# A change to a kernel

A Trainium2 kernel in Tile for eight cores. Each change is traced through the code before it is run; then its result is given, and at the end why.

## The inputs

From the reference program:

~~~python
kernel_name = 'mk_cond_resid_d4_seqx_r2_4bebe5'
~~~

The reference program's inputs, by name, type and shape, before any split over the cores:

~~~text
x: bfloat16 [32, 128, 2048]
cond_128: bfloat16 [32, 128]
fside_S_0: bfloat16 [128]
L0_cond_W0: bfloat16 [128, 128]
L0_cond_b0: bfloat16 [128]
L0_cond_W1: bfloat16 [128, 128]
L0_cond_b1: bfloat16 [128]
L0_cond_W2: bfloat16 [128, 8]
L0_cond_b2: bfloat16 [8]
L0_cond_weight: bfloat16 [8, 128, 128, 1]
L0_cond_bias_k: bfloat16 [8, 128]
L1_cond_weight: bfloat16 [128, 32, 9]
L1_cond_c_weight: bfloat16 [128, 128]
L2_cond_W0: bfloat16 [128, 128]
L2_cond_b0: bfloat16 [128]
L2_cond_W1: bfloat16 [128, 128]
L2_cond_b1: bfloat16 [128]
L2_cond_W2: bfloat16 [128, 8]
L2_cond_b2: bfloat16 [8]
L2_cond_weight: bfloat16 [8, 128, 128, 1]
L2_cond_bias_k: bfloat16 [8, 128]
L3_cond_W0: bfloat16 [128, 128]
L3_cond_b0: bfloat16 [128]
L3_cond_W1: bfloat16 [128, 128]
L3_cond_b1: bfloat16 [128]
L3_cond_W2: bfloat16 [128, 8]
L3_cond_b2: bfloat16 [8]
L3_cond_weight: bfloat16 [8, 128, 128, 1]
L3_cond_bias_k: bfloat16 [8, 128]
~~~

## The kernel

This version passes the check below.

~~~python
from concourse import mybir, bass
from concourse.libnrt import PhysicalAddress, get_dma_mask_from_physical, logical_to_physical_core_id
from concourse.masks import make_identity
BF = mybir.dt.bfloat16
F32 = mybir.dt.float32
ACT = mybir.ActivationFunctionType
ALU = mybir.AluOpType
AX = mybir.AxisListType
ET = mybir.EngineType
NB = 4
H = 2048
X0 = 272
X1 = 1040
CH = [(0, 256), (256, 256), (512, 512), (1024, 512), (1536, 512)]
ROUNDS = [(0, 0, 256), (0, 256, 256), (0, 512, 512), (0, 1024, 512), (0, 1536, 512),
          (1, 0, 512), (1, 512, 512), (1, 1024, 1024),
          (2, 0, 1024), (2, 1024, 1024), (3, 0, 1024), (3, 1024, 1024)]
ENGINES_TO_RANK0 = 3 * 16 + 4 * 8
NETS = {0: "L0", 2: "L2", 3: "L3"}
def input_shard_spec():
    return {
        "x": (("core_a", "core_b", "hbm"), None, None),
        "cond_128": (("core_a", "core_b", "hbm"), None),
    }
def kernel(tc, ins, outs):
    nc = tc.nc
    x, out = ins["x"], outs[0]
    V, S, T, G = nc.vector, nc.scalar, nc.tensor, nc.gpsimd
    with (
        tc.sbuf_pool(name="sbuf", bufs=1) as P,
        tc.sbuf_pool(name="work", bufs=3) as W,
        tc.psum_pool(name="ps", bufs=8) as PS,
        nc.allow_non_contiguous_dma(reason="a transposed 4 x 128 load and columns"),
        tc.manual_schedule(engines={ET.PE, ET.Activation, ET.DVE, ET.Pool, ET.SP}),
    ):
        recv = [P.tile([128, 7, n], BF, name=f"recv{i}") for i, (_, _, n) in enumerate(ROUNDS)]
        mine = [P.tile([128, H], BF, name=f"mine{b}") for b in range(NB)]
        def bank(name, dtype=F32):
            return PS.tile([128, 512 if dtype == F32 else 1024], dtype, name=name, tag="p")
        zero = P.tile([128, 512], BF, name="zero")
        V.memset(zero[:], 0.0)
        ident = P.tile([128, 128], BF, name="ident")
        dummy = P.tile([128, 1], BF, name="dummy")
        S.activation(dummy[:], zero[:, 0:1], ACT.Gelu)
        onesK = P.tile([128, 128], BF, name="onesK")
        V.memset(onesK[:], 1.0 / 256)
        xt = P.tile([128, NB, H + 2], BF, name="xt")
        V.memset(xt[:, :, 0:1], 0.0)
        V.memset(xt[:, :, H + 1 : H + 2], 0.0)
        Z = P.tile([128, NB, 2, H + 8], BF, name="Z")
        V.memset(Z[:, :, :, 0:4], 0.0)
        V.memset(Z[:, :, :, H + 3 : H + 8], 0.0)
        wd = P.tile([128, 10, 2, 32], BF, name="wd")
        V.memset(wd[:, 9, :, :], 0.0)
        E2 = P.tile([128, NB, 136], BF, name="E2")
        V.memset(E2[:], 0.0)
        bk = {g: P.tile([128, 128], BF, name=f"bk_{g}") for g in NETS}
        for g in NETS:
            V.memset(bk[g][:], 0.0)
        mask16 = P.tile([128, 16], BF, name="mask16")
        mask64 = P.tile([128, 128], BF, name="mask64")
        V.memset(mask64[:, 64:128], 0.0)
        gm = P.tile([128, 2], F32, name="gm")
        def load(eng, name, shape, src):
            t = P.tile(shape, BF, name=name)
            eng.dma_start(out=t[:], in_=src)
            return t
        col = lambda k: ins[k][:].unsqueeze(1)
        wview = lambda n: ins[f"{n}_cond_weight"][:, :, :, :].rearrange("k (h l) i one -> (k h) (l i one)", l=8)
        w0, w1, w2, b0, b1, b2, wt = ({} for _ in range(7))
        def lw0(e, g): w0[g] = load(e, f"w0_{g}", [128, 128], ins[f"{NETS[g]}_cond_W0"][:, :])
        def lw1(e, g): w1[g] = load(e, f"w1_{g}", [128, 128], ins[f"{NETS[g]}_cond_W1"][:, :])
        def lw2(e, g): w2[g] = load(e, f"w2_{g}", [128, 8], ins[f"{NETS[g]}_cond_W2"][:, :])
        def lb0(e, g): b0[g] = load(e, f"b0_{g}", [128, 1], col(f"{NETS[g]}_cond_b0"))
        def lb1(e, g): b1[g] = load(e, f"b1_{g}", [128, 1], col(f"{NETS[g]}_cond_b1"))
        def lb2(e, g): b2[g] = load(e, f"b2_{g}", [128, 8], ins[f"{NETS[g]}_cond_b2"][:].unsqueeze(0).broadcast_to([128, 8]))
        def lwt(e, g): wt[g] = load(e, f"wt_{g}", [128, 1024], wview(NETS[g]))
        def lbk(e, g): e.dma_start(out=bk[g][:].rearrange("(k h) c -> k h c", h=16)[:, 0, :], in_=ins[f"{NETS[g]}_cond_bias_k"][:, :])
        Y = nc.sync
        condT = load(Y, "condT", [128, NB], ins["cond_128"][:, :].rearrange("b d -> d b"))
        lw0(Y, 0)
        lw1(Y, 0)
        lw2(Y, 0)
        lb2(Y, 0)
        lw0(Y, 2)
        lw0(Y, 3)
        lwt(Y, 0)
        lw1(Y, 2)
        lw1(Y, 3)
        wn = load(Y, "wn", [128, 288], ins["L1_cond_weight"][:, :, :].rearrange("o i t -> o (i t)"))
        lw2(Y, 2)
        lw2(Y, 3)
        Y.dma_start(out=xt[:, 0, 1 : 1 + X0], in_=x[0][:, 0:X0])
        lwt(Y, 3)
        lwt(Y, 2)
        Y.dma_start(out=xt[:, 0, 1 + X0 : 1 + X1], in_=x[0][:, X0:X1])
        lbk(Y, 2)
        lbk(Y, 3)
        Y.dma_start(out=xt[:, 0, 1 + X1 : 1 + H], in_=x[0][:, X1:H])
        Y.dma_start(out=xt[:, 1, 1 : 1 + H], in_=x[1])
        Y.dma_start(out=xt[:, 2:4, 1 : 1 + H], in_=x[2:4, :, :].rearrange("b c h -> c b h"))
        lb0(G, 0)
        lb1(G, 0)
        G.affine_select(out=ident[:], in_=zero[:, 0:128], compare_op=ALU.not_equal, fill=1.0, base=0, pattern=[[-1, 128]],
                        channel_multiplier=1)
        lb0(G, 2)
        lb0(G, 3)
        lb1(G, 2)
        lb1(G, 3)
        lb2(G, 2)
        lb2(G, 3)
        lbk(G, 0)
        cwn = load(G, "cwn", [128, 128], ins["L1_cond_c_weight"][:, :])
        fs = load(G, "fs", [128, 1], col("fside_S_0"))
        maskk = P.tile([128, 8], F32, name="maskk")
        with nc.allow_low_precision(reason="sums of one 1 and zeros"):
            V.tensor_reduce(out=maskk[:], in_=ident[:].rearrange("p (k j) -> p k j", j=16), axis=AX.X, op=ALU.add)
            V.tensor_reduce(out=mask16[:], in_=ident[:].rearrange("p (k j) -> p j k", j=16), axis=AX.X, op=ALU.add)
            V.tensor_reduce(out=mask64[:, 0:64], in_=ident[:].rearrange("p (k j) -> p j k", j=64), axis=AX.X, op=ALU.add)
        V.tensor_reduce(out=gm[:], in_=maskk[:].rearrange("p (a g j) -> p g a j", g=2, j=2), axis=AX.XY, op=ALU.add)
        w2h = {g: P.tile([128, 8], BF, name=f"w2h{g}") for g in NETS}
        def prep_w(g):
            V.tensor_scalar(out=w2h[g][:], in0=w2[g][:], scalar1=0.5, scalar2=None, op0=ALU.mult)
        def fill(k, n=128):
            for _ in range(k):
                T.matmul(junk[:, 0:n], lhsT=zero[:, 0:128], rhs=zero[:, 0:n], start=True, stop=True)
        def mm_h(ps, ws, g, rhs):
            T.matmul(ps, lhsT=ws[g][:], rhs=rhs, start=True, stop=True)
        def mm_lg(lg, g, h2, bs):
            n = len(bs)
            for i, b in enumerate(bs):
                T.matmul(lg[:, i, :], lhsT=h2[:, b : b + 1].broadcast_to([128, 128]), rhs=w2h[g][:], start=i == 0, stop=False)
            T.matmul(lg, lhsT=onesK[:], rhs=b2[g][:].unsqueeze(1).broadcast_to([128, n, 8]), start=False, stop=True)
        def soft_max(lg, n, tag):
            mx = P.tile([128, n], F32, name=f"mx{tag}")
            V.reduce_max(out=mx[:], in_=lg, axis=AX.X)
            return mx
        def soft_tanh(lg, mx, n, tag):
            th = P.tile([128, n, 8], F32, name=f"th{tag}")
            if n <= 2:
                for i in range(n):
                    S.activation(th[:, i, :], lg[:, i, :], ACT.Tanh, scale=-1.0, bias=mx[:, i : i + 1])
            else:
                V.tensor_tensor(out=th[:], in0=lg, in1=mx[:].unsqueeze(2).broadcast_to([128, n, 8]), op=ALU.subtract)
                S.activation(th[:], th[:], ACT.Tanh, scale=-1.0)
            return th
        def soft_r(th, n, tag):
            rr = P.tile([128, n, 8], F32, name=f"rr{tag}")
            V.tensor_scalar(out=rr[:], in0=th[:], scalar1=1.0, scalar2=None, op0=ALU.add)
            V.reciprocal(out=rr[:], in_=rr[:])
            return rr
        def soft_own(rr, n, tag):
            own = P.tile([128, n], F32, name=f"own{tag}")
            tmp = P.tile([128, n, 8], F32, name=f"tmp{tag}")
            if n <= 2:
                for i in range(n):
                    V.scalar_tensor_tensor(out=tmp[:, i, :], in0=rr[:, i, :], scalar=-0.5, in1=maskk[:], op0=ALU.add, op1=ALU.mult,
                                           accum_out=own[:, i : i + 1])
            else:
                V.scalar_tensor_tensor(out=tmp[:], in0=rr[:], scalar=-0.5, in1=maskk[:].unsqueeze(1).broadcast_to([128, n, 8]),
                                       op0=ALU.add, op1=ALU.mult)
                V.reduce_sum(out=own[:], in_=tmp[:], axis=AX.X)
            return own
        def soft_sum(rr, n, tag):
            rs = P.tile([128, n], F32, name=f"rs{tag}")
            V.reduce_sum(out=rs[:], in_=rr[:], axis=AX.X)
            V.tensor_scalar(out=rs[:], in0=rs[:], scalar1=-4.0, scalar2=None, op0=ALU.add)
            V.reciprocal(out=rs[:], in_=rs[:])
            return rs
        def spread(dst, own, n):
            if n == 1:
                V.tensor_scalar(out=dst[:, 0, :], in0=mask16[:], scalar1=own, scalar2=None, op0=ALU.mult)
            else:
                V.tensor_tensor(out=dst, in0=own.unsqueeze(2).broadcast_to([128, n, 16]),
                                in1=mask16[:].unsqueeze(1).broadcast_to([128, n, 16]), op=ALU.mult)
        view8 = lambda t, n: t[:, 0 : 8 * n].rearrange("p (b k) -> p b k", k=8)
        E2v = E2[:, :, 7:135].rearrange("p b (j e) -> p b j e", e=8)[:, :, :, 0]
        L0 = P.tile([128, NB, 16], BF, name="L0")
        L3 = P.tile([128, NB, 16], BF, name="L3")
        BT = P.tile([128, NB, 128], BF, name="BT")
        c0 = P.tile([128, 2, NB], F32, name="c0")
        cw = P.tile([128, 5, 128], BF, name="cw")
        cwc = P.tile([128, 128], BF, name="cwc")
        cb = P.tile([128, NB], F32, name="cb")
        A2 = P.tile([128, NB, 128], BF, name="A2")
        A3T = P.tile([128, NB, 128], BF, name="A3T")
        MT = P.tile([128, NB, 128], BF, name="MT")
        a2 = P.tile([128, NB], BF, name="a2")
        a3 = P.tile([128, NB], F32, name="a3")
        d = P.tile([128, NB], F32, name="d")
        h1 = {g: P.tile([128, NB], BF, name=f"h1_{g}") for g in NETS}
        h2 = {g: P.tile([128, NB], BF, name=f"h2_{g}") for g in NETS}
        def agg_t(dst, g, rhs):
            for l in range(8):
                T.matmul(dst[..., l], lhsT=wt[g][:, 128 * l : 128 * l + 128], rhs=rhs, start=True, stop=True)
        def agg_n(dst, b):
            for l in range(8):
                T.matmul(dst, lhsT=E2[:, b, 7 - l : 135 - l], rhs=wt[2][:, 128 * l : 128 * l + 128], start=(l == 0), stop=(l == 7))
        def plus_i(dst, src, r):
            V.scalar_tensor_tensor(out=dst, in0=src, scalar=r, in1=ident[:], op0=ALU.mult, op1=ALU.add)
        STEPS = [(b, j) for b in range(NB) for j in range(len(CH))]
        zps, yps, y1s, ops = {}, {}, {}, {}
        def span(i):
            b, j = STEPS[i]
            h0, n = CH[j]
            lo = 3 if j == 0 else h0 + 8
            hi = H + 4 if j == len(CH) - 1 else h0 + n + 8
            return b, j, h0, n, lo, hi
        def s1(i):
            if i >= len(STEPS):
                return
            b, j, h0, n, lo, hi = span(i)
            zp = zps[i] = [bank("zp0"), bank("zp1")]
            for q in range(2):
                for s in range(2):
                    T.matmul(zp[q][64 * s : 64 * s + 64, 0 : hi - lo], lhsT=BT[:, b, 64 * q : 64 * q + 64],
                             rhs=xt[:, b, lo - 3 + s : hi - 3 + s], start=True, stop=True)
        def addb(eng, dst, src, bias):
            if eng is S:
                S.activation(dst, src, ACT.Identity, bias=bias)
            else:
                V.tensor_scalar(out=dst, in0=src, scalar1=bias, scalar2=None, op0=ALU.add)
        def zev(i, engs):
            if i >= len(STEPS):
                return
            b, j, h0, n, lo, hi = span(i)
            zp = zps[i]
            for q in range(2):
                addb(engs[q], Z[:, b, q, lo:hi], zp[q][:, 0 : hi - lo], c0[:, q, b : b + 1])
            if j == 0:
                if b == 0:
                    G.memset(Z[0:64, b, :, 3:4], 0.0)
                else:
                    S.activation(Z[0:64, b, :, 3:4], zero[0:64, 0:2].unsqueeze(2), ACT.Copy)
            if j == len(CH) - 1:
                S.activation(Z[64:128, b, :, H + 3 : H + 4], zero[64:128, 0:2].unsqueeze(2), ACT.Copy)
        def conv(i):
            b, j, h0, n, lo, hi = span(i)
            yp = yps[i] = bank("yp")
            for p in range(5):
                for q in range(2):
                    T.matmul(yp[64 * q : 64 * q + 64, 0:n], lhsT=cw[:, p, 64 * q : 64 * q + 64],
                             rhs=Z[:, b, q, h0 + 2 * p : h0 + 2 * p + n], start=(p == 0), stop=(p == 4))
        def halves(engs, n):
            return [(engs[0], 0, n)] if len(engs) == 1 else [(engs[0], 0, n // 2), (engs[1], n // 2, n)]
        def y1ev(i, engs):
            b, j, h0, n, lo, hi = span(i)
            y1 = y1s[i] = W.tile([128, 512], BF, name="y1")
            for e, u, v in halves(engs, n):
                addb(e, y1[:, u:v], yps[i][:, u:v], cb[:, b : b + 1])
        def s3(i):
            if i < 0:
                return
            b, j, h0, n, lo, hi = span(i)
            op = ops[i] = bank("op")
            for q in range(2):
                T.matmul(op[64 * q : 64 * q + 64, 0:n], lhsT=MT[:, b, 64 * q : 64 * q + 64], rhs=y1s[i][:, 0:n], start=True, stop=True)
        def oev(i, engs):
            if i < 0:
                return
            b, j, h0, n, lo, hi = span(i)
            for e, u, v in halves(engs, n):
                addb(e, mine[b][:, h0 + u : h0 + v], ops[i][:, u:v], d[:, b : b + 1])
        ALL = [0, 1, 2, 3]
        junk = bank("junk")
        fill(5, 512)
        sa = bank("sa")
        mm_h(sa[:, 0:4], w0, 0, condT[:])
        S.activation(h1[0][:], sa[:, 0:4], ACT.Gelu, bias=b0[0][:])
        fill(3)
        mm_h(sa[:, 4:8], w1, 0, h1[0][:])
        S.activation(h2[0][:], sa[:, 4:8], ACT.Gelu, bias=b1[0][:])
        prep_w(0)
        fill(3)
        la = bank("la")
        lg0 = view8(la, 4)
        mm_lg(lg0, 0, h2[0], ALL)
        mx0 = soft_max(lg0, NB, "0")
        th0 = soft_tanh(lg0, mx0, NB, "0")
        fill(9)
        rr0 = soft_r(th0, NB, "0")
        own0 = soft_own(rr0, NB, "0")
        spread(L0[:], own0[:], NB)
        rs0 = soft_sum(rr0, NB, "0")
        sb, sc = bank("sb"), bank("sc")
        for g, t in ((2, sb), (3, sc)):
            mm_h(t[:, 0:4], w0, g, condT[:])
            S.activation(h1[g][:], t[:, 0:4], ACT.Gelu, bias=b0[g][:])
        for g, t in ((2, sb), (3, sc)):
            mm_h(t[:, 4:8], w1, g, h1[g][:])
            S.activation(h2[g][:], t[:, 4:8], ACT.Gelu, bias=b1[g][:])
        ap0 = bank("ap0")
        agg_t(ap0[:].rearrange("p (b h l) -> p b h l", b=NB, l=8), 0, L0[:])
        def make_bt(b):
            plus_i(BT[:, b, :], ap0[:, 128 * b : 128 * b + 128], rs0[:, b : b + 1])
        prep_w(2)
        prep_w(3)
        make_bt(0)
        fill(12)
        wn3 = wn[:].rearrange("o (i t) -> o t i", t=9)
        S.activation(wd[:, 0:9, 0, :], wn3, ACT.Copy, scale=gm[:, 0:1])
        S.activation(wd[:, 0:9, 1, :], wn3, ACT.Copy, scale=gm[:, 1:2])
        lb0_, lbr = bank("lb0"), bank("lbr")
        lgb, lgbr = view8(lb0_, 2), view8(lbr, 6)
        mm_lg(lgb[:, 0:1, :], 2, h2[2], [0])
        mm_lg(lgb[:, 1:2, :], 3, h2[3], [0])
        mxb = soft_max(lgb, 2, "b")
        thb = soft_tanh(lgb, mxb, 2, "b")
        cpb = sa[:, 16:24].rearrange("p (q b) -> p q b", q=2)
        for q in range(2):
            for s in range(2):
                T.matmul(cpb[64 * s : 64 * s + 64, q, :], lhsT=bk[0][:, 64 * q : 64 * q + 64], rhs=L0[:, :, 0], start=True, stop=True)
        V.tensor_tensor(out=c0[:], in0=cpb, in1=rs0[:].unsqueeze(1).broadcast_to([128, 2, NB]), op=ALU.mult)
        tps = [bank("tpa"), bank("tpb")]
        for p in range(5):
            t = tps[p // 3][:, 128 * (p % 3) : 128 * (p % 3) + 128]
            T.matmul(t, lhsT=wd[:, 2 * p : 2 * p + 2, :, :].rearrange("o s g i -> o (s g i)"), rhs=ident[:], start=True, stop=p != 2)
            if p == 2:
                T.matmul(t, lhsT=mask64[:], rhs=ident[:], start=False, stop=True)
        rrb = soft_r(thb, 2, "b")
        S.activation(cw[:, 0:3, :], tps[0][:, 0:384].rearrange("p (t o) -> p t o", o=128), ACT.Copy)
        S.activation(cw[:, 3:5, :], tps[1][:, 0:256].rearrange("p (t o) -> p t o", o=128), ACT.Copy)
        s1(0)
        tq = bank("tq", BF)
        T.transpose(tq[:, 0:128], cwn[:], ident[:])
        fill(4)
        ownb = soft_own(rrb, 2, "b")
        spread(L3[:, 0:1, :], ownb[:, 1:2], 1)
        spread(E2v[:, 0:1, :], ownb[:, 0:1], 1)
        zev(0, (S, S))
        V.tensor_copy(out=cwc[:], in_=tq[:, 0:128])
        rsb = soft_sum(rrb, 2, "b")
        pa, pb, pc = bank("pa"), bank("pb"), bank("pc")
        agg_t(pb[:, 0:128].rearrange("p (h l) -> p h l", l=8), 3, L3[:, 0, :])
        plus_i(A3T[:, 0, :], pb[:, 0:128], rsb[:, 1:2])
        agg_n(pa[:, 0:128], 0)
        plus_i(A2[:, 0, :], pa[:, 0:128], rsb[:, 0:1])
        T.matmul(sa[:, 24:28], lhsT=cwc[:], rhs=condT[:], start=True, stop=True)
        S.activation(cb[:], sa[:, 24:28], ACT.Identity, bias=fs[:])
        conv(0)
        T.matmul(pc[:, 0:1], lhsT=bk[2][:], rhs=E2[:, 0:1, 7], start=True, stop=True)
        T.matmul(pc[:, 1:2], lhsT=bk[3][:], rhs=L3[:, 0:1, 0], start=True, stop=True)
        T.matmul(pa[:, 128:256], lhsT=A2[:, 0, :], rhs=A3T[:, 0, :], start=True, stop=True)
        y1ev(0, (V,))
        S.activation(MT[:, 0, :], pa[:, 128:256], ACT.Copy)
        V.tensor_tensor(out=a2[:, 0:1], in0=pc[:, 0:1], in1=rsb[:, 0:1], op=ALU.mult)
        V.tensor_tensor(out=a3[:, 0:1], in0=pc[:, 1:2], in1=rsb[:, 1:2], op=ALU.mult)
        s1(1)
        zev(1, (S, S))
        T.matmul(pc[:, 8:9], lhsT=A3T[:, 0, :], rhs=a2[:, 0:1], start=True, stop=True)
        V.tensor_tensor(out=d[:, 0:1], in0=pc[:, 8:9], in1=a3[:, 0:1], op=ALU.add)
        s3(0)
        oev(0, (V,))
        def rest():
            mx = soft_max(lgbr, 6, "br")
            yield
            th = soft_tanh(lgbr, mx, 6, "br")
            yield
            rr = P.tile([128, 6, 8], F32, name="rrbr")
            V.tensor_scalar(out=rr[:], in0=th[:], scalar1=1.0, scalar2=None, op0=ALU.add)
            yield
            V.reciprocal(out=rr[:], in_=rr[:])
            yield
            r = P.tile([128, 6], F32, name="rsbr")
            V.reduce_sum(out=r[:], in_=rr[:], axis=AX.X)
            own = soft_own(rr, 6, "br")
            yield
            V.tensor_scalar(out=r[:], in0=r[:], scalar1=-4.0, scalar2=None, op0=ALU.add)
            spread(E2v[:, 1:4, :], own[:, 0:3], 3)
            spread(L3[:, 1:4, :], own[:, 3:6], 3)
            V.reciprocal(out=r[:], in_=r[:])
            yield
            p3 = bank("a3r")
            agg_t(p3[:, 0:384].rearrange("p (b h l) -> p b h l", b=3, l=8), 3, L3[:, 1:4, :])
            T.matmul(p3[:, 384:387], lhsT=bk[2][:], rhs=E2[:, 1:4, 7], start=True, stop=True)
            T.matmul(p3[:, 392:395], lhsT=bk[3][:], rhs=L3[:, 1:4, 0], start=True, stop=True)
            yield
            V.tensor_tensor(out=a2[:, 1:4], in0=p3[:, 384:387], in1=r[:, 0:3], op=ALU.mult)
            V.tensor_tensor(out=a3[:, 1:4], in0=p3[:, 392:395], in1=r[:, 3:6], op=ALU.mult)
            plus_i(A3T[:, 1, :], p3[:, 0:128], r[:, 3:4])
            yield
            plus_i(A3T[:, 2, :], p3[:, 128:256], r[:, 4:5])
            plus_i(A3T[:, 3, :], p3[:, 256:384], r[:, 5:6])
            yield
            p2 = bank("a2r")
            for b in range(1, NB):
                agg_n(p2[:, 128 * b - 128 : 128 * b], b)
            yield
            plus_i(A2[:, 1, :], p2[:, 0:128], r[:, 0:1])
            yield
            plus_i(A2[:, 2, :], p2[:, 128:256], r[:, 1:2])
            plus_i(A2[:, 3, :], p2[:, 256:384], r[:, 2:3])
            yield
            p = bank("mtr")
            for b in range(1, NB):
                T.matmul(p[:, 128 * b - 128 : 128 * b], lhsT=A2[:, b, :], rhs=A3T[:, b, :], start=True, stop=True)
                T.matmul(p[:, 384 + b : 385 + b], lhsT=A3T[:, b, :], rhs=a2[:, b : b + 1], start=True, stop=True)
            S.activation(MT[:, 1:NB, :], p[:, 0:384].rearrange("p (b o) -> p b o", b=3), ACT.Copy)
            V.tensor_tensor(out=d[:, 1:4], in0=p[:, 385:388], in1=a3[:, 1:4], op=ALU.add)
        bg = rest()
        more = lambda k=1: [next(bg, None) for _ in range(k)]
        N = len(STEPS)
        conv(1)
        s1(2)
        y1ev(1, (S,))
        zev(2, (S, V))
        mm_lg(lgbr[:, 0:3, :], 2, h2[2], [1, 2, 3])
        mm_lg(lgbr[:, 3:6, :], 3, h2[3], [1, 2, 3])
        s3(1)
        oev(1, (V,))
        s1(3)
        zev(3, (S, S))
        more(2)
        for i in range(2, N):
            conv(i)
            y1ev(i, (V,))
            more()
            if i > 2:
                s3(i - 1)
                oev(i - 1, (V,))
            if i == 2:
                make_bt(1)
                more()
            if i in (4, 5):
                make_bt(i - 2)
            more()
            s1(i + 2)
            zev(i + 2, (S, S))
            more(2 if i == 5 else 1)
        s3(N - 1)
        oev(N - 1, (V,))
        outv = out[:, :, :].rearrange("(r b) p n -> b p r n", b=NB)
        with tc.collective(
            replica_groups=[list(range(8))], shared_outs=[t[:] for t in recv], sems=len(ROUNDS)
        ) as cc:
            for arm in tc.SwitchCoreId([ET.Pool, ET.SP], n=512):
                rank = arm.logical % 8
                if rank == 0:
                    cc.wait_entry_barrier(synchronizes=[recv[0][:]])
                    for i, (b, h0, n) in enumerate(ROUNDS):
                        nc.sync.dma_start(out=out[b][:, h0 : h0 + n], in_=mine[b][:, h0 : h0 + n])
                        cc.wait_inc(cc.sems[i], ENGINES_TO_RANK0, acquire=[recv[i][:]])
                        nc.sync.dma_start(out=outv[b][:, 1:8, h0 : h0 + n], in_=recv[i][:])
                else:
                    dst = logical_to_physical_core_id(arm.logical - rank, arm.node_id_4 & 1, trn_type="TRN2")
                    mask = get_dma_mask_from_physical(arm.pa.phys, dst)
                    assert bin(mask).count("1") == (16 if rank < 4 else 8), (rank, mask)
                    for i, (b, h0, n) in enumerate(ROUNDS):
                        cc.remote_dma(
                            recv[i][:, rank - 1, :], mine[b][:, h0 : h0 + n], remote_sem=cc.sems[i],
                            pid=PhysicalAddress.from_phys(dst).pnc, routing_id=arm.pa.rid, dma_engine_mask=mask,
                        )
~~~

## The check

Each version is built for the chip and then run in the instruction-level simulator with its race detector on. The run must end, and the outputs must be finite and agree with the reference within bounds. A version can fail by a data race, a semaphore race, a deadlock, NaN or inf, wrong values, a read of memory that it has not written, or a refusal by the build. The simulator fills memory that was never written with NaN and refuses most reads of bytes that still belong to an earlier tile. Tile gives a tile its slot at its first write; tiles of one tag take their slots in the order in which the code first writes them, while other ready work may be reordered; a deadlock over slots is found when the kernel is built.

## Change 1, to the kernel above

~~~diff
--- before.py
+++ after.py
@@ -1,4 +1,5 @@
-from concourse import mybir, bass
+from contextlib import ExitStack
+from concourse import mybir
 from concourse.libnrt import PhysicalAddress, get_dma_mask_from_physical, logical_to_physical_core_id
 from concourse.masks import make_identity
 BF = mybir.dt.bfloat16
@@ -11,10 +12,11 @@
 H = 2048
 X0 = 272
 X1 = 1040
-CH = [(0, 256), (256, 256), (512, 512), (1024, 512), (1536, 512)]
-ROUNDS = [(0, 0, 256), (0, 256, 256), (0, 512, 512), (0, 1024, 512), (0, 1536, 512),
-          (1, 0, 512), (1, 512, 512), (1, 1024, 1024),
-          (2, 0, 1024), (2, 1024, 1024), (3, 0, 1024), (3, 1024, 1024)]
+CH = [[256, 256, 256, 256, 512, 512]] + 3 * [[256, 512, 512, 512, 256]]
+STEPS = [(b, sum(c[:j]), n, j == 0, j == len(c) - 1) for b, c in enumerate(CH) for j, n in enumerate(c)]
+ROUNDS = [(0, 0, 256), (0, 256, 256), (0, 512, 256), (0, 768, 256), (0, 1024, 512), (0, 1536, 512),
+          (1, 0, 768), (1, 768, 512), (1, 1280, 768),
+          (2, 0, 1280), (2, 1280, 768), (3, 0, 1280), (3, 1280, 768)]
 ENGINES_TO_RANK0 = 3 * 16 + 4 * 8
 NETS = {0: "L0", 2: "L2", 3: "L3"}
 def input_shard_spec():
@@ -31,6 +33,7 @@
         tc.sbuf_pool(name="work", bufs=3) as W,
         tc.psum_pool(name="ps", bufs=8) as PS,
         nc.allow_non_contiguous_dma(reason="a transposed 4 x 128 load and columns"),
+        ExitStack() as stack,
         tc.manual_schedule(engines={ET.PE, ET.Activation, ET.DVE, ET.Pool, ET.SP}),
     ):
         recv = [P.tile([128, 7, n], BF, name=f"recv{i}") for i, (_, _, n) in enumerate(ROUNDS)]
@@ -118,6 +121,7 @@
             V.tensor_reduce(out=mask16[:], in_=ident[:].rearrange("p (k j) -> p j k", j=16), axis=AX.X, op=ALU.add)
             V.tensor_reduce(out=mask64[:, 0:64], in_=ident[:].rearrange("p (k j) -> p j k", j=64), axis=AX.X, op=ALU.add)
         V.tensor_reduce(out=gm[:], in_=maskk[:].rearrange("p (a g j) -> p g a j", g=2, j=2), axis=AX.XY, op=ALU.add)
+        cc = stack.enter_context(tc.collective(replica_groups=[list(range(8))], shared_outs=[t[:] for t in recv], sems=len(ROUNDS)))
         w2h = {g: P.tile([128, 8], BF, name=f"w2h{g}") for g in NETS}
         def prep_w(g):
             V.tensor_scalar(out=w2h[g][:], in0=w2[g][:], scalar1=0.5, scalar2=None, op0=ALU.mult)
@@ -198,18 +202,14 @@
                 T.matmul(dst, lhsT=E2[:, b, 7 - l : 135 - l], rhs=wt[2][:, 128 * l : 128 * l + 128], start=(l == 0), stop=(l == 7))
         def plus_i(dst, src, r):
             V.scalar_tensor_tensor(out=dst, in0=src, scalar=r, in1=ident[:], op0=ALU.mult, op1=ALU.add)
-        STEPS = [(b, j) for b in range(NB) for j in range(len(CH))]
         zps, yps, y1s, ops = {}, {}, {}, {}
         def span(i):
-            b, j = STEPS[i]
-            h0, n = CH[j]
-            lo = 3 if j == 0 else h0 + 8
-            hi = H + 4 if j == len(CH) - 1 else h0 + n + 8
-            return b, j, h0, n, lo, hi
+            b, h0, n, first, last = STEPS[i]
+            return b, h0, n, 3 if first else h0 + 8, H + 4 if last else h0 + n + 8
         def s1(i):
             if i >= len(STEPS):
                 return
-            b, j, h0, n, lo, hi = span(i)
+            b, h0, n, lo, hi = span(i)
             zp = zps[i] = [bank("zp0"), bank("zp1")]
             for q in range(2):
                 for s in range(2):
@@ -223,19 +223,19 @@
         def zev(i, engs):
             if i >= len(STEPS):
                 return
-            b, j, h0, n, lo, hi = span(i)
+            b, h0, n, lo, hi = span(i)
             zp = zps[i]
             for q in range(2):
                 addb(engs[q], Z[:, b, q, lo:hi], zp[q][:, 0 : hi - lo], c0[:, q, b : b + 1])
-            if j == 0:
+            if lo == 3:
                 if b == 0:
                     G.memset(Z[0:64, b, :, 3:4], 0.0)
                 else:
                     S.activation(Z[0:64, b, :, 3:4], zero[0:64, 0:2].unsqueeze(2), ACT.Copy)
-            if j == len(CH) - 1:
+            if hi == H + 4:
                 S.activation(Z[64:128, b, :, H + 3 : H + 4], zero[64:128, 0:2].unsqueeze(2), ACT.Copy)
         def conv(i):
-            b, j, h0, n, lo, hi = span(i)
+            b, h0, n, lo, hi = span(i)
             yp = yps[i] = bank("yp")
             for p in range(5):
                 for q in range(2):
@@ -244,21 +244,21 @@
         def halves(engs, n):
             return [(engs[0], 0, n)] if len(engs) == 1 else [(engs[0], 0, n // 2), (engs[1], n // 2, n)]
         def y1ev(i, engs):
-            b, j, h0, n, lo, hi = span(i)
+            b, h0, n, lo, hi = span(i)
             y1 = y1s[i] = W.tile([128, 512], BF, name="y1")
             for e, u, v in halves(engs, n):
                 addb(e, y1[:, u:v], yps[i][:, u:v], cb[:, b : b + 1])
         def s3(i):
             if i < 0:
                 return
-            b, j, h0, n, lo, hi = span(i)
+            b, h0, n, lo, hi = span(i)
             op = ops[i] = bank("op")
             for q in range(2):
                 T.matmul(op[64 * q : 64 * q + 64, 0:n], lhsT=MT[:, b, 64 * q : 64 * q + 64], rhs=y1s[i][:, 0:n], start=True, stop=True)
         def oev(i, engs):
             if i < 0:
                 return
-            b, j, h0, n, lo, hi = span(i)
+            b, h0, n, lo, hi = span(i)
             for e, u, v in halves(engs, n):
                 addb(e, mine[b][:, h0 + u : h0 + v], ops[i][:, u:v], d[:, b : b + 1])
         ALL = [0, 1, 2, 3]
@@ -378,25 +378,32 @@
             V.tensor_tensor(out=a2[:, 1:4], in0=p3[:, 384:387], in1=r[:, 0:3], op=ALU.mult)
             V.tensor_tensor(out=a3[:, 1:4], in0=p3[:, 392:395], in1=r[:, 3:6], op=ALU.mult)
             plus_i(A3T[:, 1, :], p3[:, 0:128], r[:, 3:4])
+            p2 = bank("a2r")
+            agg_n(p2[:, 0:128], 1)
+            yield
+            plus_i(A2[:, 1, :], p2[:, 0:128], r[:, 0:1])
+            yield
+            def product(b0, b1):
+                n = b1 - b0
+                p = bank("mtr")
+                for b in range(b0, b1):
+                    T.matmul(p[:, 128 * (b - b0) : 128 * (b - b0) + 128], lhsT=A2[:, b, :], rhs=A3T[:, b, :], start=True, stop=True)
+                    T.matmul(p[:, 384 + b : 385 + b], lhsT=A3T[:, b, :], rhs=a2[:, b : b + 1], start=True, stop=True)
+                S.activation(MT[:, b0:b1, :], p[:, 0 : 128 * n].rearrange("p (b o) -> p b o", b=n), ACT.Copy)
+                V.tensor_tensor(out=d[:, b0:b1], in0=p[:, 384 + b0 : 384 + b1], in1=a3[:, b0:b1], op=ALU.add)
+            product(1, 2)
             yield
             plus_i(A3T[:, 2, :], p3[:, 128:256], r[:, 4:5])
             plus_i(A3T[:, 3, :], p3[:, 256:384], r[:, 5:6])
             yield
             p2 = bank("a2r")
-            for b in range(1, NB):
-                agg_n(p2[:, 128 * b - 128 : 128 * b], b)
-            yield
-            plus_i(A2[:, 1, :], p2[:, 0:128], r[:, 0:1])
-            yield
-            plus_i(A2[:, 2, :], p2[:, 128:256], r[:, 1:2])
-            plus_i(A2[:, 3, :], p2[:, 256:384], r[:, 2:3])
-            yield
-            p = bank("mtr")
-            for b in range(1, NB):
-                T.matmul(p[:, 128 * b - 128 : 128 * b], lhsT=A2[:, b, :], rhs=A3T[:, b, :], start=True, stop=True)
-                T.matmul(p[:, 384 + b : 385 + b], lhsT=A3T[:, b, :], rhs=a2[:, b : b + 1], start=True, stop=True)
-            S.activation(MT[:, 1:NB, :], p[:, 0:384].rearrange("p (b o) -> p b o", b=3), ACT.Copy)
-            V.tensor_tensor(out=d[:, 1:4], in0=p[:, 385:388], in1=a3[:, 1:4], op=ALU.add)
+            for b in range(2, NB):
+                agg_n(p2[:, 128 * b : 128 * b + 128], b)
+            yield
+            plus_i(A2[:, 2, :], p2[:, 256:384], r[:, 1:2])
+            plus_i(A2[:, 3, :], p2[:, 384:512], r[:, 2:3])
+            yield
+            product(2, 4)
         bg = rest()
         more = lambda k=1: [next(bg, None) for _ in range(k)]
         N = len(STEPS)
@@ -410,43 +417,36 @@
         oev(1, (V,))
         s1(3)
         zev(3, (S, S))
-        more(2)
         for i in range(2, N):
             conv(i)
             y1ev(i, (V,))
-            more()
             if i > 2:
                 s3(i - 1)
                 oev(i - 1, (V,))
-            if i == 2:
-                make_bt(1)
-                more()
-            if i in (4, 5):
-                make_bt(i - 2)
-            more()
             s1(i + 2)
             zev(i + 2, (S, S))
-            more(2 if i == 5 else 1)
+            if i == 3:
+                make_bt(1)
+            if i in (7, 8):
+                make_bt(i - 5)
+            more(1 if i in (2, 3) else 3 if i < 7 else 1)
         s3(N - 1)
         oev(N - 1, (V,))
         outv = out[:, :, :].rearrange("(r b) p n -> b p r n", b=NB)
-        with tc.collective(
-            replica_groups=[list(range(8))], shared_outs=[t[:] for t in recv], sems=len(ROUNDS)
-        ) as cc:
-            for arm in tc.SwitchCoreId([ET.Pool, ET.SP], n=512):
-                rank = arm.logical % 8
-                if rank == 0:
-                    cc.wait_entry_barrier(synchronizes=[recv[0][:]])
-                    for i, (b, h0, n) in enumerate(ROUNDS):
-                        nc.sync.dma_start(out=out[b][:, h0 : h0 + n], in_=mine[b][:, h0 : h0 + n])
-                        cc.wait_inc(cc.sems[i], ENGINES_TO_RANK0, acquire=[recv[i][:]])
-                        nc.sync.dma_start(out=outv[b][:, 1:8, h0 : h0 + n], in_=recv[i][:])
-                else:
-                    dst = logical_to_physical_core_id(arm.logical - rank, arm.node_id_4 & 1, trn_type="TRN2")
-                    mask = get_dma_mask_from_physical(arm.pa.phys, dst)
-                    assert bin(mask).count("1") == (16 if rank < 4 else 8), (rank, mask)
-                    for i, (b, h0, n) in enumerate(ROUNDS):
-                        cc.remote_dma(
-                            recv[i][:, rank - 1, :], mine[b][:, h0 : h0 + n], remote_sem=cc.sems[i],
-                            pid=PhysicalAddress.from_phys(dst).pnc, routing_id=arm.pa.rid, dma_engine_mask=mask,
-                        )
+        for arm in tc.SwitchCoreId([ET.Pool, ET.SP], n=512):
+            rank = arm.logical % 8
+            if rank == 0:
+                cc.wait_entry_barrier(synchronizes=[recv[0][:]])
+                for i, (b, h0, n) in enumerate(ROUNDS):
+                    nc.sync.dma_start(out=out[b][:, h0 : h0 + n], in_=mine[b][:, h0 : h0 + n])
+                    cc.wait_inc(cc.sems[i], ENGINES_TO_RANK0, acquire=[recv[i][:]])
+                    nc.sync.dma_start(out=outv[b][:, 1:8, h0 : h0 + n], in_=recv[i][:])
+            else:
+                dst = logical_to_physical_core_id(arm.logical - rank, arm.node_id_4 & 1, trn_type="TRN2")
+                mask = get_dma_mask_from_physical(arm.pa.phys, dst)
+                assert bin(mask).count("1") == (16 if rank < 4 else 8), (rank, mask)
+                for i, (b, h0, n) in enumerate(ROUNDS):
+                    cc.remote_dma(
+                        recv[i][:, rank - 1, :], mine[b][:, h0 : h0 + n], remote_sem=cc.sems[i],
+                        pid=PhysicalAddress.from_phys(dst).pnc, routing_id=arm.pa.rid, dma_engine_mask=mask,
+                    )
~~~

### Trace

1. The diff, in order.
- Imports: `ExitStack` comes in, `bass` goes.
- `CH` becomes four lists, and `STEPS` holds (b, h0, n, first, last). `ROUNDS` goes from 12 to 13 entries, which sets the `recv` shapes and the semaphore count.
- `ExitStack() as stack` stands between the pools and `tc.manual_schedule`. `cc` is entered after the `gm` reduction.
- `span`, `s1`, `zev`, `conv`, `y1ev`, `s3` and `oev` use the new tuple.
- `rest()` is reordered: batch 1's product comes first, and there are two `a2r` and two `mtr` banks (tag `p`).
- The main loop changes the places of `make_bt` and `more`.
- The final `with tc.collective` is gone; its body is dedented.

2. Names. `bass` is used nowhere in the remaining body. `STEPS` is now global, and its comprehension reads only `CH`. In `product(b0, b1)` the parameters shadow the dicts `b0` and `b1` only inside `product`, which reads `A2`, `A3T`, `a2` and `a3` and writes `MT` and `d`. Closed.

3. Steps by hand. Batch 0 has lengths 256, 256, 256, 256, 512, 512, so steps 0 to 5 start at 0, 256, 512, 768, 1024, 1536. Batch 1 is steps 6 to 10, starting at 0, 256, 768, 1280, 1792. Batch 2 is 11 to 15 and batch 3 is 16 to 20, so N = 21.

4. Does any `s1` overflow a bank or `xt`? Step 0 has lo 3, hi 264: 261 columns. Step 5 has 1544 to 2052: 508. Step 7 has 264 to 776: 512, exactly one fp32 bank. Step 10 has 1800 to 2052: 252. The largest `xt` index is 2052 - 3 + 1 = 2049, exclusive end 2050 = H + 2. Within bounds.

5. Does `conv` read unwritten `Z`? `rhs=Z[:, b, q, h0 + 2 * p : h0 + 2 * p + n]` ends at h0 + n + 8, which is that step's hi except on the last step. There it ends at 2056; columns 2052 to 2055 come from the opening memset, and hi is 2052. Spans are contiguous: 3–264, 264–520, 520–776 and so on. Columns 0 to 3 are memset and column 3 is written by step 0.

6. Do `if lo == 3` and `if hi == H + 4` pick the right steps? A non-first lo is at least 264. A non-last hi equals 2052 only with h0 + n = 2044, which no step has. Closed.

7. Pieces of `rest()`, counted by yields: 1 max, 2 tanh, 3 add, 4 reciprocal, 5 sum and own, 6 spreads, 7 `a3r` matmuls, 8 a2, a3, A3T[1] and `agg_n(p2[:, 0:128], 1)`, 9 A2[1], 10 `product(1, 2)`, 11 A3T[2] and A3T[3], 12 second `a2r`, 13 A2[2] and A2[3], 14 `product(2, 4)`.

8. When do they run? `more(1 if i in (2, 3) else 3 if i < 7 else 1)` gives i=2: 1; i=3: 2; i=4: 3–5; i=5: 6–8; i=6: 9–11; i=7: 12; i=8: 13; i=9: 14.

9. Is `MT[:, 1]` written before its read? `s3(i - 1)` first touches batch 1 at i = 7 (step 6); piece 10 ran at the end of i = 6, and it writes `d[:, 1:2]` too. Batch 2's first `s3` is step 11 at i = 12 and batch 3's is step 16 at i = 17; piece 14 ran at i = 9. Closed with one iteration of margin for batch 1.

10. Is `BT` written before `s1`? `s1(6)` runs at i = 4, and `make_bt(1)` at the end of i = 3. `s1(11)` runs at i = 9, `make_bt(2)` at i = 7. `s1(16)` runs at i = 14, `make_bt(3)` at i = 8. Closed.

11. Index agreement in the new banks. The first `p2` is written and read at 0:128 with `r[:, 0:1]`. The second is written at `128 * b` for b = 2, 3, that is 256:512, and read at 256:384 and 384:512 with r columns 1 and 2. `product(1, 2)` writes 0:128 and column 385 and reads `384 + b0 : 384 + b1` = 385:386. `product(2, 4)` writes 0:256 and columns 386, 387, and reads 386:388. No unwritten column is read.

12. Does a later `start=True` in the same bank spoil an earlier sum? The Trainium skill's PSUM page says `first_mm` clears the bits over the bank and quadrants but not the data. In `agg_n`, b = 2 finishes at l = 7 before b = 3 starts; every matmul in `product` is a closed group. The two lbr groups are also sequential. No open group is cut.

13. Slots of tag `p`, eight. Could the longer lives of `ap0` (now until i = 8) and `lbr` (now until piece 2, i = 3) fill them? At i = 3, code order holds ap0 and lbr, then yp, op and two zp in turn, each with its evacuation following before the next stage: at most 4 with later readers. At i = 6 the holders are ap0, p3 and p2, plus at most two zp; `zev(8)` precedes `more`, so `mtr` is the fourth tile there. At i = 7 ap0 and the second p2 remain. No allocation waits for a reader behind it in the tensor queue. The work pool: `y1ev(i)` then `s3(i - 1)` leaves two live `y1` tiles of three.

14. Prologue. `more(2)` is gone, so `lgbr` is first read at the end of i = 2; it was written before `s3(1)`. At i = 2, `s3(1)` is skipped by `if i > 2`, having run already. `s1(4)` follows `s1(3)`, and `s1` returns for index 21 and above. Every step is done once.

15. Output rounds. Batch 0: 256×4, 512×2 = 2048. Batch 1: 768 + 512 + 768. Batches 2 and 3: 1280 + 768. Starts match the running sums. `recv` stays at 7 × 8192 × 2 = 114688 bytes per partition, now in 13 tiles each a multiple of 128 bytes, so space does not grow. Each `mine` slice read is fully written by `oev` over the same batch.

16. Semaphores. `sems=len(ROUNDS)` is 13, and indices 0 to 12 are used. Each is met by ranks 1–3 with 16 and ranks 4–7 with 8: 48 + 32 = 80 = `ENGINES_TO_RANK0`, one wait per semaphore. The mask assert does not depend on n. One semaphore per round means no other round can fill the count.

17. Early entry of `cc`. Could a peer's write meet a local access of `recv`? Between entry and the switch nothing reads or writes `recv`; the only reader is `in_=recv[i][:]` on rank 0 after `cc.wait_inc(..., acquire=[recv[i][:]])`. Readiness given earlier therefore exposes no earlier use. The remaining Pool work after entry is `G.memset(Z[0:64, b, :, 3:4], 0.0)`, which needs only local data. Any entry wait there is met since every core reaches the same line without peer data.

18. Exit order. `stack` unwinds after `manual_schedule` and before the pools, so `cc` closes while `recv` is still allocated. Whether the collective's closing work may lie outside the manual region is not decided by the printed lines, and the Trainium skill does not say. All rounds are already in the code before that point.

19. Weighing. No dataflow, bounds, slot or counting fault was found. The tightest new access is `s3(6)` at i = 7 reading `MT[:, 1]`, closed by `product(1, 2)` at the end of i = 6. The remaining doubt is the interleaved nesting of `cc` and the schedule region, which would show as a build refusal or a semaphore complaint. The forecast is a pass.

Verdict before the run: it passes the check (chance of passing: 77 in 100).

### Result

The version passed the check.

## Why change 1 passed

A near version read memory that it had not written, or went out of bounds:

~~~text
concourse.bass_interp.WorkerFailure: Worker process crashed during simulation: 1 (exit code 1), 2 (exit code 1), 3 (exit code 1), 4 (exit code 1), 5 (exit code 1), 6 (exit code 1), 7 (exit code 1), 8 (exit code 1)
Worker 1 raised RuntimeError: Attempt to read data for sbuf tensor MT_230 (id: 75) accessed memory that's uninitialized
(The other workers' errors are in this exception's `raised`, and on stderr.)
~~~

From that version to this one:

~~~diff
--- before.py
+++ after.py
@@ -379,4 +379,18 @@
             V.tensor_tensor(out=a3[:, 1:4], in0=p3[:, 392:395], in1=r[:, 3:6], op=ALU.mult)
             plus_i(A3T[:, 1, :], p3[:, 0:128], r[:, 3:4])
+            p2 = bank("a2r")
+            agg_n(p2[:, 0:128], 1)
+            yield
+            plus_i(A2[:, 1, :], p2[:, 0:128], r[:, 0:1])
+            yield
+            def product(b0, b1):
+                n = b1 - b0
+                p = bank("mtr")
+                for b in range(b0, b1):
+                    T.matmul(p[:, 128 * (b - b0) : 128 * (b - b0) + 128], lhsT=A2[:, b, :], rhs=A3T[:, b, :], start=True, stop=True)
+                    T.matmul(p[:, 384 + b : 385 + b], lhsT=A3T[:, b, :], rhs=a2[:, b : b + 1], start=True, stop=True)
+                S.activation(MT[:, b0:b1, :], p[:, 0 : 128 * n].rearrange("p (b o) -> p b o", b=n), ACT.Copy)
+                V.tensor_tensor(out=d[:, b0:b1], in0=p[:, 384 + b0 : 384 + b1], in1=a3[:, b0:b1], op=ALU.add)
+            product(1, 2)
             yield
             plus_i(A3T[:, 2, :], p3[:, 128:256], r[:, 4:5])
@@ -384,18 +398,11 @@
             yield
             p2 = bank("a2r")
-            for b in range(1, NB):
-                agg_n(p2[:, 128 * b - 128 : 128 * b], b)
-            yield
-            plus_i(A2[:, 1, :], p2[:, 0:128], r[:, 0:1])
-            yield
-            plus_i(A2[:, 2, :], p2[:, 128:256], r[:, 1:2])
-            plus_i(A2[:, 3, :], p2[:, 256:384], r[:, 2:3])
-            yield
-            p = bank("mtr")
-            for b in range(1, NB):
-                T.matmul(p[:, 128 * b - 128 : 128 * b], lhsT=A2[:, b, :], rhs=A3T[:, b, :], start=True, stop=True)
-                T.matmul(p[:, 384 + b : 385 + b], lhsT=A3T[:, b, :], rhs=a2[:, b : b + 1], start=True, stop=True)
-            S.activation(MT[:, 1:NB, :], p[:, 0:384].rearrange("p (b o) -> p b o", b=3), ACT.Copy)
-            V.tensor_tensor(out=d[:, 1:4], in0=p[:, 385:388], in1=a3[:, 1:4], op=ALU.add)
+            for b in range(2, NB):
+                agg_n(p2[:, 128 * b : 128 * b + 128], b)
+            yield
+            plus_i(A2[:, 2, :], p2[:, 256:384], r[:, 1:2])
+            plus_i(A2[:, 3, :], p2[:, 384:512], r[:, 2:3])
+            yield
+            product(2, 4)
         bg = rest()
         more = lambda k=1: [next(bg, None) for _ in range(k)]
@@ -421,9 +428,7 @@
             if i == 3:
                 make_bt(1)
-                more()
-            if i in (6, 7):
-                make_bt(i - 4)
-            if i > 3:
-                more(2)
+            if i in (7, 8):
+                make_bt(i - 5)
+            more(1 if i in (2, 3) else 3 if i < 7 else 1)
         s3(N - 1)
         oev(N - 1, (V,))
~~~

The place that could most easily have broken is the first use of `MT[:, 1]` and `d[:, 1:2]`. Batch 1 starts at step 6, so `s3(i - 1)` first reads `MT[:, 1]` at i = 7. Nothing initialises `MT`, so its writer must come earlier in the code. `product(1, 2)` is piece 10 of `rest()`. `more(1 if i in (2, 3) else 3 if i < 7 else 1)` ends i = 6 with 1 + 1 + 3 + 3 + 3 = 11 pieces run, so `MT` and `d` for batch 1 are written one iteration before the read.

The near version made all three products in one final piece, the 13th, and advanced by one piece at i = 3 and two per iteration after it. By the end of i = 6 it had run 7 pieces; the 13th came at the end of i = 9. `s3(6)`, `s3(7)` and `s3(8)` stood ahead of it, which fits the message's uninitialized read of `MT_230`. The message names the tensor, not the reader, so `s3(6)` is the likely first.

Both edits are needed by count (not run separately): the new pieces at the old rate reach piece 10 only at i = 8, and the old pieces at the new rate reach 11 of 13 by i = 6. The deciding rule, a write before the first read, comes from the check and the message; the order comes from the code.

On a chip. No chip run of this version is shown, and a pass in the simulator leaves that open.

The trace in hindsight. The forecast was right. Step 9, resting on the counts in steps 7 and 8, decided it: piece 10 runs at the end of i = 6 and `s3(6)` at i = 7, one iteration of margin, as recounted.

Step 4 has a slip: "2052 - 3 + 1 = 2049". The sum is 2050, the exclusive end that the same sentence goes on to give; the highest index is 2049, so its in-bounds finding stands.

Step 18 left open whether the collective may close outside the manual region. The pass settles that for the build and simulator only.

To carry over. When background work is split into generator pieces and advanced by a per-iteration count, add up the pieces run before each tile's first reader, and recheck whenever the pieces or the rate change.
